# A change to a kernel

A Trainium2 kernel in raw Bass. Each change is traced through the code before it is run; then its result is given, and at the end why.

## The inputs

The reference program's inputs, by name, type and shape:

~~~text
x: float32 [64, 128, 384]
adj: float32 [64, 128, 128]
L0_gnn_W_left: float32 [2, 384, 384]
L0_gnn_W_right: float32 [2, 384, 384]
L0_gnn_W_lin: float32 [2, 384, 384]
L0_gnn_b_lin: float32 [2, 384]
L0_gnn_ln_a: float32 [2, 384]
L0_gnn_ln_b: float32 [2, 384]
L1_gnn_Wl: float32 [2, 384, 384]
L1_gnn_bl: float32 [2, 384]
L1_gnn_Ws: float32 [2, 384, 384]
L1_gnn_bs: float32 [2, 384]
L1_gnn_Wr: float32 [2, 384, 384]
L1_gnn_br: float32 [2, 384]
L1_gnn_ln_w: float32 [2, 384]
L1_gnn_ln_b: float32 [2, 384]
L2_gnn_Wq: float32 [384, 384]
L2_gnn_Wk: float32 [384, 384]
L2_gnn_Wv: float32 [384, 384]
L2_gnn_bv: float32 [384]
L2_gnn_Wo: float32 [384, 384]
L2_gnn_bo: float32 [384]
L3_gnn_W_left: float32 [384, 384]
L3_gnn_b_left: float32 [384]
L3_gnn_W_self: float32 [384, 384]
L3_gnn_b_self: float32 [384]
L3_gnn_W_right: float32 [384, 384]
L3_gnn_b_right: float32 [384]
L3_gnn_gamma: float32 [384]
L3_gnn_beta: float32 [384]
~~~

## The kernel

This version passes the check below. Parts that the changes do not touch are left out, as marked.

~~~python
from contextlib import ExitStack
import concourse.bass as bass
from concourse import mybir
F32 = mybir.dt.float32
F32R = mybir.dt.float32r
ALU = mybir.AluOpType
ACT = mybir.ActivationFunctionType
AX_X = mybir.AxisListType.X
B, S, H = 64, 128, 384
P = 128
KC = H // P
GB = 2
NIT = B // (2 * GB)
HE = H + 2
BN = 6
# ... lines 16 to 22 left out
    def sb(self, name, shape, dt=F32):
        return self.ctx.enter_context(self.nc.sbuf_tensor(self.prefix + name, [P] + shape, dt))
    def ps(self, name, shape):
        return self.ctx.enter_context(self.nc.psum_tensor(self.prefix + name, [P] + shape, F32))
    def sem(self, name):
        self.sems.append(self.nc.alloc_semaphore(self.prefix + name))
        return self.sems[-1]
class Shared:
    SLOTS = 6
    def __init__(self, nc, ctx):
        sb = lambda name, shape: ctx.enter_context(nc.sbuf_tensor(name, [P] + shape, F32))
# ... lines 34 to 40 left out
        self.xin = [sb(f"xin{p}", [GB, H]) for p in range(2)]
        self.adjin = [sb(f"adjin{p}", [GB, S]) for p in range(2)]
        self.o = [sb(f"o{p}", [GB, H]) for p in range(2)]
        self.x_loaded = [nc.alloc_semaphore(f"x_loaded{p}") for p in range(2)]
        self.adj_loaded = [nc.alloc_semaphore(f"adj_loaded{p}") for p in range(2)]
        self.stored = [nc.alloc_semaphore(f"stored{p}") for p in range(2)]
# ... lines 47 to 73 left out
def first(it):
    return isinstance(it, int) and it == 0
# ... lines 76 to 87 left out
def split_product(pe, out, his, los, rhis, rlos, first=True, close=True, late=None):
# ... lines 89 to 99 left out
def after(eng, sem, count):
    if not isinstance(count, int) or count > 0:
        eng.wait_ge(sem, count)
def gat_phase(nc, x_in, adj, b_lin, ln_a, ln_b, ln_a_cols, ln_b_cols, shared, weights, next_weights, next_adj, x_out, adj_t_out):
# ... lines 104 to 106 left out
    with ExitStack() as ctx:
# ... lines 108 to 120 left out
        xin, adjin, o = shared.xin, shared.adjin, shared.o
        x_loaded, adj_loaded, stored = shared.x_loaded, shared.adj_loaded, shared.stored
        base = shared.enter()
        xres = [m.sb(f"xres{p}", [GB, H]) for p in range(2)]
        adj_t = [m.sb(f"adj_t{p}", [GB, S]) for p in range(2)]
        masks = [m.sb(f"masks{p}", [GB, 2, S]) for p in range(2)]
        h_f = m.sb("h_f", [KC, GB, S])
        h_hi = [m.sb(f"h_hi{p}", [KC, GB, S], F32R) for p in range(2)]
        h_lo = [m.sb(f"h_lo{p}", [KC, GB, S], F32R) for p in range(2)]
# ... lines 130 to 153 left out
        ystats = m.sb("ystats", [GB, BN])
        ymv = [m.sb(f"ymv{p}", [GB, 2]) for p in range(2)]
        yv = m.sb("yv", [GB])
        yr = [m.sb(f"yr{p}", [GB]) for p in range(2)]
# ... lines 158 to 161 left out
        c_loaded = m.sem("c_loaded")
# ... lines 163 to 167 left out
        xin_free = [m.sem(f"xin_free{p}") for p in range(2)]
        tp_ready = m.sem("tp_ready")
        f_ready = m.sem("f_ready")
        hh_ready = m.sem("hh_ready")
        h_ready = m.sem("h_ready")
# ... lines 173 to 181 left out
        a_ready = m.sem("a_ready")
# ... lines 183 to 199 left out
        yst_ready = m.sem("yst_ready")
        ymv_ready = m.sem("ymv_ready")
        yv_ready = m.sem("yv_ready")
        yr_ready = m.sem("yr_ready")
        o_ready = m.sem("o_ready")
# ... lines 205 to 211 left out
        def next_of(it, k):
            return (it, (k + 1) // 2, (k + 1) % 2) if k < n - 1 else (it + 1, 0, 0)
# ... lines 214 to 265 left out
        def _(pool):
            pool.wait_ge(c_loaded, 16 * 6)
            def open_visit(it, l, p, v):
                if l == 0:
                    pool.wait_ge(adjt_ready, 2 * it + p + 1)
                    pool.sem_inc(pool_gate, 1)
                    pool.affine_select(out=masks[p][:, :, 0, :], in_=adj_t[p][:], compare_op=ALU.is_ge, fill=0.0,
                                       base=0, pattern=[[0, GB], [-1, S]], channel_multiplier=1)
                    pool.affine_select(out=masks[p][:, :, 1, :], in_=adjin[p][:], compare_op=ALU.is_gt, fill=0.0,
                                       base=0, pattern=[[0, GB], [1, S]], channel_multiplier=-1).then_inc(mask_ready, 1)
# ... lines 276 to 291 left out
            def half(it, k, has_prev, has_next):
                v = n * it + k
                pi, pl, pp = prev_of(it, k)
                ni, nl, np_ = next_of(it, k)
# ... lines 296 to 314 left out
        def _(act):
# ... lines 316 to 319 left out
            def open_visit(it, l, p, v):
                act.wait_ge(tp_ready, v + 1)
                if l == 0:
                    act.wait_ge(adjt_stored[p], 16 * it + 16)
                    act.activation(adj_t[p][:], tp[:, :, H:512], ACT.Copy).then_inc(adjt_ready, 1)
                    for b in range(GB):
                        i = act.activation(h_f[:, :, b, :], tp[:, b, 0:H].rearrange("p (c s) -> p c s", c=KC), ACT.Copy)
                else:
                    for c in range(KC):
                        i = act.activation(h_f[:, c], tp[:, :, c * P:(c + 1) * P], ACT.Relu,
                                           bias=b_cols[:, c:c + 1], scale=a_cols[:, c:c + 1])
                i.then_inc(f_ready, 1)
# ... lines 332 to 342 left out
            def keep_x(it, p, v):
                act.wait_ge(x_loaded[p], base + 16 * it + 16)
                act.wait_ge(tp_ready, v + 1)
                after(act, y_ready, 2 * it + p - 1)
                act.activation(xres[p][:], xin[p][:], ACT.Copy).then_inc(xin_free[p], 1)
# ... lines 348 to 352 left out
            def half(it, k, has_prev, has_next):
                v = n * it + k
                pi, pl, pp = prev_of(it, k)
                ni, nl, np_ = next_of(it, k)
# ... lines 357 to 378 left out
        def _(dve):
# ... lines 380 to 429 left out
            def out_stats(it, p):
                g = 2 * it + p
                dve.wait_ge(y_ready, g + 1)
                for b in range(GB):
                    dve.bn_stats(ystats[:, b], y[p][:, b]).then_inc(yst_ready, 1)
            def out_variance(it, p):
                g = 2 * it + p
                dve.wait_ge(yst_ready, GB * (g + 1))
                dve.sem_inc(dve_gate, 1)
                for b in range(GB):
                    dve.bn_aggr(ymv[p][:, b], ystats[:, b]).then_inc(ymv_ready, 1)
                dve.wait_ge(ymv_ready, GB * (g + 1))
                dve.tensor_scalar(yv[:].unsqueeze(2), ymv[p][:, :, 1:2], 1e-5, None, ALU.add).then_inc(yv_ready, 1)
            def output(it, p):
                g = 2 * it + p
                dve.wait_ge(yr_ready, g + 1)
                dve.wait_ge(stored[p], base + 16 * it + 16)
                for b in range(GB):
                    i = dve.tensor_scalar(o[p][:, b], y[p][:, b], ymv[p][:, b, 0:1], yr[p][:, b:b + 1],
                                          ALU.subtract, ALU.mult)
                i.then_inc(o_ready, 1)
            def half(it, k, has_prev, has_next):
                v = n * it + k
                pi, pl, pp = prev_of(it, k)
                ni, nl, np_ = next_of(it, k)
# ... lines 455 to 519 left out
        def _(pe):
            def open_visit(it, l, p, v):
                after(pe, f_ready, v)
                if l == 0:
                    pe.wait_ge(x_loaded[p], base + 16 * it + 16)
                    pe.wait_ge(adj_loaded[p], base + 16 * it + 16)
                    src = xin[p]
                else:
                    pe.wait_ge(tn_ready, v - 1)
                    src = tn
                for b in range(GB):
                    for c in range(KC):
                        i = pe.transpose(tp[:, b, c * P:(c + 1) * P], src[:, b, c * P:(c + 1) * P], ident[:])
                    if l == 0:
                        i = pe.transpose(tp[:, b, H:512], adjin[p][:, b], ident[:])
                i.then_inc(tp_ready, 1)
# ... lines 536 to 577 left out
            def half(it, k, has_prev, has_next):
                v = n * it + k
                l, p = k // 2, k % 2
                ni, nl, np_ = next_of(it, k)
# ... lines 582 to 592 left out
def digcn_phase(nc, x_in, adj_t, b_up, b_self, b_low, ln_g, ln_b, ln_g_cols, ln_b_cols, shared, next_weights, next_adj, x_out):
# ... lines 594 to 597 left out
    with ExitStack() as ctx:
# ... lines 599 to 608 left out
        xin, adjin, o = shared.xin, shared.adjin, shared.o
        x_loaded, adj_loaded, stored = shared.x_loaded, shared.adj_loaded, shared.stored
        base = shared.enter()
        xres = [m.sb(f"xres{p}", [GB, H]) for p in range(2)]
        adj_d = [m.sb(f"adj_d{p}", [GB]) for p in range(2)]
        masks = [m.sb(f"masks{p}", [GB, 2, S]) for p in range(2)]
        h_f = m.sb("h_f", [KC, GB, S])
        h_hi = [m.sb(f"h_hi{p}", [KC, GB, S], F32R) for p in range(2)]
        h_lo = [m.sb(f"h_lo{p}", [KC, GB, S], F32R) for p in range(2)]
# ... lines 618 to 624 left out
        mx = m.sb("mx", [GB])
        nb = m.sb("nb", [GB])
# ... lines 627 to 648 left out
        ystats = m.sb("ystats", [GB, BN])
        ymv = m.sb("ymv", [GB, 2])
        yv = m.sb("yv", [GB])
        yr = [m.sb(f"yr{p}", [GB]) for p in range(2)]
        ynm = [m.sb(f"ynm{p}", [GB]) for p in range(2)]
# ... lines 654 to 657 left out
        c_loaded = m.sem("c_loaded")
# ... lines 659 to 663 left out
        xin_free = [m.sem(f"xin_free{p}") for p in range(2)]
        tp_ready = m.sem("tp_ready")
        f_ready = m.sem("f_ready")
        hh_ready = m.sem("hh_ready")
        h_ready = m.sem("h_ready")
# ... lines 669 to 675 left out
        mx_ready = m.sem("mx_ready")
        nb_ready = m.sem("nb_ready")
# ... lines 678 to 684 left out
        a_ready = m.sem("a_ready")
# ... lines 686 to 701 left out
        yst_ready = m.sem("yst_ready")
        ymv_ready = m.sem("ymv_ready")
        yv_ready = m.sem("yv_ready")
        yr_ready = m.sem("yr_ready")
        ynm_ready = m.sem("ynm_ready")
        o_ready = m.sem("o_ready")
# ... lines 708 to 715 left out
        def next_of(it, k):
            return (it, (k + 1) // 2, (k + 1) % 2) if k < n - 1 else (it + 1, 0, 0)
# ... lines 718 to 761 left out
        def _(pool):
            def open_visit(it, l, p, v):
                if l == 0:
                    pool.wait_ge(adj_loaded[p], base + 16 * it + 16)
                    after(pool, au_ready, v - 1)
                    pool.sem_inc(pool_gate, 1)
                    pool.affine_select(out=masks[p][:, :, 0, :], in_=adjin[p][:], compare_op=ALU.is_gt, fill=0.0,
                                       base=0, pattern=[[0, GB], [-1, S]], channel_multiplier=1)
                    pool.affine_select(out=masks[p][:, :, 1, :], in_=adjin[p][:], compare_op=ALU.is_gt, fill=0.0,
                                       base=0, pattern=[[0, GB], [1, S]], channel_multiplier=-1).then_inc(mask_ready, 1)
# ... lines 772 to 803 left out
            def half(it, k, has_prev, has_next):
                v = n * it + k
                pi, pl, pp = prev_of(it, k)
                ni, nl, np_ = next_of(it, k)
# ... lines 808 to 827 left out
        def _(act):
# ... lines 829 to 832 left out
            def open_visit(l, v):
                act.wait_ge(tp_ready, v + 1)
                if l == 0:
                    for b in range(GB):
                        i = act.activation(h_f[:, :, b, :], tp[:, b, 0:H].rearrange("p (c s) -> p c s", c=KC), ACT.Copy)
                else:
                    for c in range(KC):
                        i = act.activation(h_f[:, c], tp[:, :, c * P:(c + 1) * P], ACT.Relu,
                                           bias=b_cols[:, c:c + 1], scale=g_cols[:, c:c + 1])
                i.then_inc(f_ready, 1)
# ... lines 843 to 854 left out
            def take_self(b, p, v):
                act.wait_ge(pj_ready, JOBS * v + LO_JOBS + b + 1)
                act.activation(vself[:, b], pj[:, (LO_JOBS + b) % RING, 0:H], ACT.Copy,
                               scale=dself[p][:, b:b + 1]).then_inc(self_taken, 1)
            def exps(it, l, p, v):
# ... lines 860 to 862 left out
                if l:
                    act.wait_ge(nb_ready, ML * 2 * it + 2 * (l - 1) + p + 1)
                for b in range(GB):
                    act.activation(e_s[:, b], us[:, 0, b], ACT.Exp, scale=1.0 / TEMPER,
                                   bias=nb[:, b:b + 1] if l else 0.0,
                                   accum_out=esum[p][:, b:b + 1]).then_inc(e_ready, 1)
            def take_transposed(it, l, p):
                c = ML * 2 * it + 2 * (l - 1) + p
                act.wait_ge(et_ready, c + 1)
                act.activation(e_t[:], us[:, 1], ACT.Copy).then_inc(et_taken, 1)
            def take_attention(v):
                act.wait_ge(au_ready, v + 1)
                act.activation(a_hi[:], au[:], ACT.Copy).then_inc(ah_ready, 1)
# ... lines 876 to 881 left out
            def keep_x(it, p, v):
                act.wait_ge(tp_ready, v + 1)
                after(act, y_ready, 2 * it + p - 1)
                act.activation(xres[p][:], xin[p][:], ACT.Copy).then_inc(xin_free[p], 1)
            def output(it, p):
                act.wait_ge(ynm_ready, 2 * it + p + 1)
                act.wait_ge(stored[p], base + 16 * it + 16)
                for b in range(GB):
                    i = act.activation(o[p][:, b], y[p][:, b], ACT.Identity, scale=yr[p][:, b:b + 1], bias=ynm[p][:, b:b + 1])
                i.then_inc(o_ready, 1)
            def half(it, k, has_prev, has_next):
                v = n * it + k
                pi, pl, pp = prev_of(it, k)
                ni, nl, np_ = next_of(it, k)
# ... lines 896 to 937 left out
            act.wait_ge(c_loaded, 16 * CONSTS)
            halves(act, L, half, last)
        @block.vector
        def _(dve):
            dve.memset(v_hi[:, :, :, H:HE].bitcast(F32), 1.0).then_inc(dconst, 1)
            dve.memset(v_lo[:, :, :, H:HE].bitcast(F32), 0.0).then_inc(dconst, 1)
            def split_weights(l):
                for w in range(3 * l, 3 * l + 3):
                    dve.wait_ge(w_hi_done, w + 1)
                    dve.tensor_tensor(w_lo[:, w], raw[:, w], w_hi[:, w].bitcast(F32), ALU.subtract).then_inc(w_ready, 1)
# ... lines 948 to 953 left out
            def open_visit(p, v):
                dve.wait_ge(hh_ready, v + 1)
                dve.tensor_tensor(h_lo[p][:], h_f[:], h_hi[p][:].bitcast(F32), ALU.subtract).then_inc(h_ready, 1)
            def row_max(it, l, p, v):
                c = ML * 2 * it + 2 * (l - 1) + p
                dve.wait_ge(us_ready, v + 1)
                dve.tensor_reduce(mx[:], us[:, 0], AX_X, ALU.max).then_inc(mx_ready, 1)
                dve.wait_ge(mx_ready, c + 1)
                dve.tensor_scalar(nb[:], mx[:], -1.0 / TEMPER, None, ALU.mult).then_inc(nb_ready, 1)
            def diagonal(it, p, v):
# ... lines 964 to 969 left out
                dve.tensor_tensor(dself[p][:], diag[:], adj_d[p][:], ALU.mult).then_inc(d_ready, 1)
            def take_f32(j, l, v):
                dve.wait_ge(pj_ready, JOBS * v + j + 1)
                dve.tensor_tensor(v_f[:, j // 2, j % 2], pj[:, j % RING, 0:H], v_bias[:, 3 * l + j % 2],
                                  ALU.add).then_inc(f32_taken, 1)
            def take_lo(j, v):
                dve.wait_ge(hi_ready, LO_JOBS * v + j + 1)
                dve.tensor_tensor(v_lo[:, j // 2, j % 2, 0:H], v_f[:, j // 2, j % 2],
                                  v_hi[:, j // 2, j % 2, 0:H].bitcast(F32), ALU.subtract).then_inc(lo_ready, 1)
            def take_attention(v):
                dve.wait_ge(ah_ready, v + 1)
                dve.tensor_tensor(a_lo[:], au[:], a_hi[:].bitcast(F32), ALU.subtract).then_inc(a_ready, 1)
            def close_sums(p, v):
                dve.wait_ge(cx_ready, v + 1)
                dve.scalar_tensor_tensor(part[:].unsqueeze(2), esum[p][:].unsqueeze(2), 1e-10, cx[:, :, H:H + 1],
                                         ALU.mult, ALU.add).then_inc(part_ready, 1)
                after(dve, tn_ready, v)
                for b in range(GB):
                    dve.wait_ge(own_ready, GB * v + b + 1)
                    dve.tensor_tensor(cn[:, b], cx[:, b, 0:H], own[:, b], ALU.add).then_inc(cn_ready, 1)
                dve.wait_ge(part_ready, v + 1)
                dve.tensor_tensor(den[:], part[:], dself[p][:], ALU.add).then_inc(den_ready, 1)
                dve.wait_ge(den_ready, v + 1)
                dve.scalar_tensor_tensor(dd[:], den[:], 1e-12, den[:], ALU.mult, ALU.mult).then_inc(dd_ready, 1)
            def close_stats(v):
                for b in range(GB):
                    dve.wait_ge(cn_ready, GB * v + b + 1)
                    dve.bn_stats(stats[:, b], cn[:, b]).then_inc(st_ready, 1)
            def close_variance(v):
                dve.wait_ge(st_ready, GB * (v + 1))
                dve.sem_inc(dve_gate, 1)
                for b in range(GB):
                    dve.bn_aggr(mv[:, b], stats[:, b]).then_inc(mv_ready, 1)
                dve.wait_ge(mv_ready, GB * (v + 1))
                dve.wait_ge(dd_ready, v + 1)
                dve.tensor_tensor(vs[:].unsqueeze(2), mv[:, :, 1:2], dd[:].unsqueeze(2), ALU.add).then_inc(vs_ready, 1)
            def shift(v):
                dve.wait_ge(rr_ready, v + 1)
                dve.scalar_tensor_tensor(nm[:].unsqueeze(2), mv[:, :, 0:1], -1.0, rr[:].unsqueeze(2), ALU.mult,
                                         ALU.mult).then_inc(nm_ready, 1)
            def residual(it, p):
                g = 2 * it + p
                after(dve, o_ready, g - 1)
                dve.wait_ge(xin_free[p], it + 1)
                dve.wait_ge(t3_ready, g + 1)
                dve.scalar_tensor_tensor(y[p][:], t3[:], 0.0, xres[p][:], ALU.max, ALU.add).then_inc(y_ready, 1)
            def out_stats(it, p):
                dve.wait_ge(y_ready, 2 * it + p + 1)
                for b in range(GB):
                    dve.bn_stats(ystats[:, b], y[p][:, b]).then_inc(yst_ready, 1)
            def out_variance(it, p):
                g = 2 * it + p
                dve.wait_ge(yst_ready, GB * (g + 1))
                dve.sem_inc(dve_gate, 1)
                for b in range(GB):
                    dve.bn_aggr(ymv[:, b], ystats[:, b]).then_inc(ymv_ready, 1)
                dve.wait_ge(ymv_ready, GB * (g + 1))
                dve.tensor_scalar(yv[:].unsqueeze(2), ymv[:, :, 1:2], 1e-5, None, ALU.add).then_inc(yv_ready, 1)
            def out_shift(it, p):
                g = 2 * it + p
                dve.wait_ge(yr_ready, g + 1)
                dve.scalar_tensor_tensor(ynm[p][:].unsqueeze(2), ymv[:, :, 0:1], -1.0, yr[p][:].unsqueeze(2), ALU.mult,
                                         ALU.mult).then_inc(ynm_ready, 1)
            def half(it, k, has_prev, has_next):
                v = n * it + k
                l, p = k // 2, k % 2
                pi, pl, pp = prev_of(it, k)
                ni, nl, np_ = next_of(it, k)
# ... lines 1038 to 1071 left out
            def last():
# ... lines 1073 to 1082 left out
                dve.tensor_tensor(t2[:], tn[:], g_row[:].unsqueeze(1).broadcast_to([P, GB, H]), ALU.mult).then_inc(t2_ready, 1)
                dve.wait_ge(t2_ready, g + 1)
                dve.tensor_tensor(t3[:], t2[:], b_row[:].unsqueeze(1).broadcast_to([P, GB, H]), ALU.add).then_inc(t3_ready, 1)
                residual(NIT - 1, 1)
                out_stats(NIT - 1, 1)
                out_variance(NIT - 1, 1)
                out_shift(NIT - 1, 1)
            adjacency_diagonal(0, 0, 0)
            open_visit(0, 0)
            split_weights(0)
            dve.wait_ge(c_loaded, 16 * CONSTS)
            halves(dve, L, half, last)
        @block.tensor
        def _(pe):
            def open_visit(it, l, p, v):
                if l == 0:
                    pe.wait_ge(x_loaded[p], base + 16 * it + 16)
                    src = xin[p]
                else:
                    pe.wait_ge(tn_ready, v - 1)
                    src = tn
                for b in range(GB):
                    for c in range(KC):
                        i = pe.transpose(tp[:, b, c * P:(c + 1) * P], src[:, b, c * P:(c + 1) * P], ident[:])
                i.then_inc(tp_ready, 1)
            def scores(v):
                pe.wait_ge(f_ready, v + 1)
                after(pe, e_ready, GB * v)
                for b in range(GB):
                    for c in range(KC):
                        i = pe.matmul(us[:, 0, b], h_f[:, c, b], h_f[:, c, b], start=(c == 0), stop=(c == KC - 1))
                i.then_inc(us_ready, 1)
            def transpose_exps(it, l, p, v):
                pe.wait_ge(e_ready, GB * (v + 1))
                after(pe, et_taken, ML * 2 * it + 2 * (l - 1) + p)
# ... lines 1118 to 1120 left out
            def project(j, it, l, p, v):
                if j == 0:
                    pe.wait_ge(h_ready, v + 1)
                if j in (1, 2):
                    after(pe, self_taken, GB * (v - 1) + j)
                else:
                    after(pe, f32_taken, LO_JOBS * v + (j - RING + 1 if j else 0))
                b, s = (j // 2, j % 2) if j < LO_JOBS else (j - LO_JOBS, 2)
                if first(it):
                    pe.wait_ge(w_ready, 3 * l + s + 1)
                w = 3 * l + s
                split_product(
                    pe, pj[:, j % RING, 0:H], [h_hi[p][:, c, b] for c in range(KC)], [h_lo[p][:, c, b] for c in range(KC)],
                    [w_hi[:, w, c] for c in range(KC)], [w_lo[:, w, c] for c in range(KC)]).then_inc(pj_ready, 1)
            def attend(v):
                after(pe, cn_ready, GB * v)
                pe.wait_ge(a_ready, v + 1)
                if first(v):
# ... lines 1139 to 1144 left out
            def half(it, k, has_prev, has_next):
                v = n * it + k
                l, p = k // 2, k % 2
                ni, nl, np_ = next_of(it, k)
# ... lines 1149 to 1155 left out
                if has_next:
                    open_visit(ni, nl, np_, v + 1)
                for j in range(4, JOBS):
                    project(j, it, l, p, v)
                attend(v)
            open_visit(0, 0, 0, 0)
            halves(pe, L, half, lambda: None)
def mha_phase(nc, x_in, adj, b_v, b_o, shared, next_weights, next_adj, x_out):
    n = 2
    HEADS = 12
    D = H // HEADS
    R = P // D
    SCALE = float(H) ** -0.5
    HJ = HEADS // 3
    with ExitStack() as ctx:
        m = Memory(nc, ctx, "mh_")
        raw, ident, mhalf_c = shared.raw, shared.ident, shared.mhalf_c
        w_count = list(shared.loads)
        w_hi = m.sb("w_hi", [4, KC, H], F32R)
        w_lo = m.sb("w_lo", [4, KC, H], F32R)
        bv_row = m.sb("bv_row", [H])
        bo_row = m.sb("bo_row", [H])
        xin, adjin, o = shared.xin, shared.adjin, shared.o
# ... lines 1179 to 1208 stand in the diff
        c_loaded = m.sem("c_loaded")
        w_hi_done = m.sem("w_hi_done")
        w_ready = m.sem("w_ready")
# ... lines 1212 to 1218 stand in the diff
        qk_taken = m.sem("qk_taken")
        v_done = m.sem("v_done")
# ... lines 1221 to 1232 stand in the diff
        p_ready = m.sem("p_ready")
        et_done = m.sem("et_done")
        et_taken = m.sem("et_taken")
        av_done = m.sem("av_done")
        oh_ready = m.sem("oh_ready")
        av_taken = m.sem("av_taken")
        wo_done = m.sem("wo_done")
        wo_taken = m.sem("wo_taken")
        yst_ready = m.sem("yst_ready")
# ... lines 1242 to 1247 stand in the diff
            return ra[:, (job + k) % 2, :]
        def e_bank(i):
            return rb[:, (i if i < 3 else i + 1) % 2, :]
        def v_bank():
            return rb[:, 1, :]
        def prev_of(it, k):
            return (it, 0) if k else (it - 1, 1)
        def next_of(it, k):
            return (it, 1) if k == 0 else (it + 1, 0)
        @block.sync
        def _(sp):
            def load_x(it, p, x=x_in, at=None):
                after(sp, xin_free[p], it)
                at = (2 * it + p) * GB if at is None else at
                sp.dma_start(xin[p][:], x[bass.ds(at, GB)].rearrange("b s h -> s b h")).then_inc(x_loaded[p], 16)
            def load_adj(it, p, a=adj, at=None):
                after(sp, a_ready, GB * R * (2 * it + p - 1))
                at = (2 * it + p) * GB if at is None else at
                sp.dma_start(adjin[p][:], a[bass.ds(at, GB)].rearrange("b s t -> s b t")).then_inc(adj_loaded[p], 16)
            def store(it, p):
                sp.wait_ge(o_ready, 2 * it + p + 1)
                g = (2 * it + p) * GB
                sp.dma_start(x_out[bass.ds(g, GB)].rearrange("b s h -> s b h"), o[p][:]).then_inc(stored[p], 16)
            sp.dma_start(bv_row[:], b_v.partition_broadcast(P)).then_inc(c_loaded, 16)
            sp.dma_start(bo_row[:], b_o.partition_broadcast(P)).then_inc(c_loaded, 16)
# ... lines 1273 to 1275 left out
            sp.wait_ge(w_ready, 4)
            shared.load(sp, next_weights)
            with sp.Fori(1, NIT - 1) as it:
                for p in range(2):
                    load_x(it + 1, p)
                    store(it - 1, p)
                    load_adj(it + 1, p)
            for p in range(2):
                sp.wait_ge(stored[p], base + 32)
                load_x(NIT, p, x_out, GB * p)
                store(NIT - 2, p)
                load_adj(NIT, p, next_adj, GB * p)
            for p in range(2):
                store(NIT - 1, p)
        @block.gpsimd
        def _(pool):
            def normalise(b, v):
                pool.wait_ge(rd_ready, GB * v + b + 1)
                for i in range(3):
# ... lines 1295 to 1317 stand in the diff
            def split_weights(*slots):
                for w in slots:
                    act.wait_ge(shared.loaded[w], 16 * w_count[w])
# ... lines 1321 to 1329 stand in the diff
                               ACT.Copy).then_inc(qk_taken, 1)
            def take_e(b, parts, v):
                for i in parts:
                    act.wait_ge(et_done, 3 * (GB * v + b) + i + 1)
                    act.activation(at[:, HJ * i:HJ * (i + 1)], e_bank(3 * b + i).rearrange("p (h s) -> p h s", h=HJ),
                                   ACT.Copy).then_inc(et_taken, 1)
            def take_o(b, k, v):
                act.wait_ge(av_done, GB * v + b + 1)
                act.activation(o_hi[:], a_bank(3 + 3 * b, k)[:, 0:H].rearrange("p (c s) -> p c s", c=KC),
                               ACT.Copy).then_inc(oh_ready, 1)
            def exps(part, b, v):
                if part == 0:
                    act.wait_ge(nb_ready, GB * v + b + 1)
# ... lines 1343 to 1356 stand in the diff
                    exps(2, 1, v - 1)
                    take_o(0, k, v - 1)
                    take_e(1, (0, 1, 2), v - 1)
                if has_next:
                    open_visit(0, v + 1, k)
                exps(0, 0, v)
                if has_prev:
                    take_o(1, k, v - 1)
                if has_next:
                    open_visit(1, v + 1, k)
                exps(1, 0, v)
                exps(2, 0, v)
            def last():
                v = n * NIT - 1
                exps(0, 1, v)
# ... lines 1372 to 1396 stand in the diff
            def scale_scores(it, b, p, v):
                dve.wait_ge(adj_loaded[p], base + 16 * it + 16)
                dve.wait_ge(sc_ready, GB * v + b + 1)
                for r in range(R):
                    dve.scalar_tensor_tensor(a_s[b][:, KC * r:KC * (r + 1)], sc[:, r, 0:KC * S].rearrange("p (c s) -> p c s", c=KC),
                                             SCALE, adjin[p][:, b].unsqueeze(1).broadcast_to([P, KC, S]),
# ... lines 1403 to 1427 stand in the diff
                                  o_hi[:].bitcast(F32), ALU.subtract).then_inc(av_taken, 1)
            def add_x(it, b, p, k, v):
# ... lines 1430 to 1477 stand in the diff
                    add_x(pi, 1, pp, k, v - 1)
# ... lines 1479 to 1508 stand in the diff
            def open_visit(it, b, p, v, k):
                if b == 0:
                    pe.wait_ge(x_loaded[p], base + 16 * it + 16)
# ... lines 1512 to 1518 stand in the diff
            def project_qk(c, k, v):
                if first(v):
                    pe.wait_ge(w_ready, 2)
                if c == 0:
                    pe.wait_ge(h_ready, GB * (v + 1))
                elif c == 1:
                    after(pe, wo_taken, GB * (v - 1))
                else:
                    pe.wait_ge(qk_taken, KC * v + 1)
                for w in range(2):
                    i = split_product(
                        pe, a_bank(c, k)[:, w * GB * S:(w + 1) * GB * S],
                        [w_hi[:, w, i, c * P:(c + 1) * P] for i in range(KC)],
                        [w_lo[:, w, i, c * P:(c + 1) * P] for i in range(KC)],
                        [h_hi[:, i].rearrange("p b s -> p (b s)") for i in range(KC)],
                        [h_lo[:, i].rearrange("p b s -> p (b s)") for i in range(KC)])
                i.then_inc(qk_done, 1)
            def project_v(b, v, has_prev):
                if has_prev:
                    pe.wait_ge(et_taken, 6 * (v - 1) + 3 * b + 2)
                else:
                    after(pe, v_taken, GB * v + b)
                if first(v):
                    pe.wait_ge(w_ready, 3)
                split_product(pe, v_bank()[:, 0:H], [h_hi[:, c, b] for c in range(KC)], [h_lo[:, c, b] for c in range(KC)],
                              [w_hi[:, 2, c] for c in range(KC)], [w_lo[:, 2, c] for c in range(KC)]).then_inc(v_done, 1)
            def scores(b, v):
                pe.wait_ge(qk_taken, KC * (v + 1))
                after(pe, a_ready, R * (GB * v + b))
                for c in range(KC):
                    for r in range(R):
# ... lines 1550 to 1552 left out
            def transpose_attention(b, parts, v, projects):
                for i in parts:
                    pe.wait_ge(p_ready, 3 * (GB * v + b) + i + 1)
                    if (b, i) == (0, 0):
                        after(pe, et_taken, 6 * v)
# ... lines 1558 to 1563 left out
                    for h in range(HJ):
                        t = pe.transpose(e_bank(3 * b + i)[:, h * S:(h + 1) * S], a_s[b][:, HJ * i + h], ident[:])
                    t.then_inc(et_done, 1)
            def attend(b, p, k, v, projects):
                pe.wait_ge(et_taken, 6 * v + 3 * b + 3)
                if b == 0:
                    if projects:
                        pe.wait_ge(qk_taken, KC * (v + 1) + 2)
                    else:
                        after(pe, wo_taken, GB * v)
                        after(pe, av_taken, GB * v)
                else:
                    pe.wait_ge(wo_taken, GB * v + 1)
                out = a_bank(3 + 3 * b, k)
                for c in range(KC):
                    for r in range(R):
                        h = R * c + r
# ... lines 1581 to 1583 left out
            def project_out(b, k, v, projects):
                pe.wait_ge(av_taken, GB * v + b + 1)
                if first(v):
# ... lines 1587 to 1589 left out
                split_product(pe, a_bank(4 + 4 * b, k)[:, 0:H], [o_hi[:, c] for c in range(KC)], [o_lo[:, c] for c in range(KC)],
                              [w_hi[:, 3, c] for c in range(KC)], [w_lo[:, 3, c] for c in range(KC)]).then_inc(wo_done, 1)
            def half(it, k, has_prev, has_next):
                v = n * it + k
                pi, pp = prev_of(it, k)
                ni, np_ = next_of(it, k)
# ... lines 1596 to 1603 left out
                if has_prev:
                    attend(0, pp, k, v - 1, True)
# ... lines 1606 to 1609 left out
                if has_next:
                    open_visit(ni, 0, np_, v + 1, k)
# ... lines 1612 to 1614 left out
                if has_prev:
                    attend(1, pp, k, v - 1, True)
# ... lines 1617 to 1675 left out
~~~

## The check

Each version is built for the chip and then run in the instruction-level simulator with its race detector on. The run must end, and the outputs must be finite and agree with the reference within bounds. A version can fail by a data race, a semaphore race, a deadlock, NaN or inf, wrong values, a read of memory that it has not written, or a refusal by the build. The simulator fills memory that was never written with NaN and refuses most reads of bytes that still belong to an earlier tile.

## Change 1, to the kernel above

~~~diff
--- before.py
+++ after.py
@@ -1179,30 +1179,28 @@
         x_loaded, adj_loaded, stored = shared.x_loaded, shared.adj_loaded, shared.stored
         base = shared.enter()
         xres = [m.sb(f"xres{p}", [GB, H]) for p in range(2)]
-        h_f = m.sb("h_f", [KC, GB, S])
         h_hi = m.sb("h_hi", [KC, GB, S], F32R)
         h_lo = m.sb("h_lo", [KC, GB, S], F32R)
         qk = m.sb("qk", [KC, 2, GB, S])
         v_s = [m.sb(f"v_s{p}", [GB, H]) for p in range(2)]
         a_s = [m.sb(f"a_s{b}", [HEADS, S]) for b in range(GB)]
         e_s = [m.sb(f"e_s{b}", [HEADS, S]) for b in range(GB)]
-        mx = [m.sb(f"mx{b}", [HEADS]) for b in range(GB)]
+        nb = [m.sb(f"nb{b}", [HEADS]) for b in range(GB)]
+        a_half = [m.sb(f"a_half{b}", [HEADS, S // 2]) for b in range(GB)]
         mn = [m.sb(f"mn{b}", [HEADS]) for b in range(GB)]
-        nb = [m.sb(f"nb{b}", [HEADS]) for b in range(GB)]
-        zero = [m.sb(f"zero{b}", [HEADS]) for b in range(GB)]
-        pad = [m.sb(f"pad{b}", [HEADS]) for b in range(GB)]
-        keep = [m.sb(f"keep{b}", [HEADS]) for b in range(GB)]
+        low = [m.sb(f"low{b}", [HEADS]) for b in range(GB)]
         esum = [m.sb(f"esum{b}", [HEADS]) for b in range(GB)]
         rec = m.sb("rec", [HEADS])
         rd = [m.sb(f"rd{b}", [HEADS]) for b in range(GB)]
         at = m.sb("at", [HEADS, S])
         o_hi = m.sb("o_hi", [KC, S], F32R)
         o_lo = m.sb("o_lo", [KC, S], F32R)
-        y = m.sb("y", [GB, H])
+        y = [m.sb(f"y{k}", [GB, H]) for k in range(n)]
         ystats = m.sb("ystats", [GB, BN])
-        ymv = m.sb("ymv", [GB, 2])
+        ymv = [m.sb(f"ymv{k}", [GB, 2]) for k in range(n)]
         yv = m.sb("yv", [GB])
         yr = m.sb("yr", [GB])
+        ynm = m.sb("ynm", [GB])
         ra = m.ps("ra", [2, 512])
         rb = m.ps("rb", [2, 512])
         sc = m.ps("sc", [R, 512])
@@ -1212,7 +1210,6 @@
         dve_gate = m.sem("dve_gate")
         xin_free = [m.sem(f"xin_free{p}") for p in range(2)]
         tp_ready = m.sem("tp_ready")
-        f_ready = m.sem("f_ready")
         hh_ready = m.sem("hh_ready")
         h_ready = m.sem("h_ready")
         qk_done = m.sem("qk_done")
@@ -1221,12 +1218,10 @@
         v_taken = m.sem("v_taken")
         sc_ready = m.sem("sc_ready")
         a_ready = m.sem("a_ready")
-        mx_ready = m.sem("mx_ready")
         nb_ready = m.sem("nb_ready")
+        half_ready = m.sem("half_ready")
         mn_ready = m.sem("mn_ready")
-        zero_ready = m.sem("zero_ready")
-        pad_ready = m.sem("pad_ready")
-        keep_ready = m.sem("keep_ready")
+        low_ready = m.sem("low_ready")
         e_ready = m.sem("e_ready")
         rec_ready = m.sem("rec_ready")
         rd_ready = m.sem("rd_ready")
@@ -1242,6 +1237,7 @@
         ymv_ready = m.sem("ymv_ready")
         yv_ready = m.sem("yv_ready")
         yr_ready = m.sem("yr_ready")
+        ynm_ready = m.sem("ynm_ready")
         o_ready = m.sem("o_ready")
         block = ctx.enter_context(nc.Block())
         def a_bank(job, k):
@@ -1295,23 +1291,42 @@
                     heads = slice(HJ * i, HJ * (i + 1))
                     pool.tensor_tensor(a_s[b][:, heads], e_s[b][:, heads],
                                        rd[b][:, heads].unsqueeze(2).broadcast_to([P, HJ, S]), ALU.mult).then_inc(p_ready, 1)
+            def halve(b, v):
+                pool.wait_ge(a_ready, R * (GB * v + b + 1))
+                pool.tensor_tensor(a_half[b][:], a_s[b][:, :, 0:S // 2], a_s[b][:, :, S // 2:S],
+                                   ALU.add).then_inc(half_ready, 1)
+            def keep_x(it, p, v):
+                pool.wait_ge(x_loaded[p], base + 16 * it + 16)
+                pool.wait_ge(tp_ready, GB * (v + 1))
+                after(pool, wo_taken, GB * (v - 1))
+                pool.tensor_tensor(xres[p][:], xin[p][:], bo_row[:].unsqueeze(1).broadcast_to([P, GB, H]),
+                                   ALU.add).then_inc(xin_free[p], 1)
             def out_norm(v):
                 pool.wait_ge(yv_ready, v + 1)
+                after(pool, ynm_ready, v)
                 pool.tensor_tensor(yr[:], yv[:], mhalf_c[:], ALU.pow).then_inc(yr_ready, 1)
             def half(it, k, has_prev, has_next):
                 v = n * it + k
+                ni, np_ = next_of(it, k)
                 if has_prev:
                     normalise(0, v - 1)
                 if not first(it):
                     out_norm(v - 2)
                 if has_prev:
+                    halve(1, v - 1)
                     normalise(1, v - 1)
+                halve(0, v)
+                if has_next:
+                    keep_x(ni, np_, v + 1)
             def last():
                 v = n * NIT - 1
                 normalise(0, v)
                 out_norm(v - 1)
+                halve(1, v)
                 normalise(1, v)
                 out_norm(v)
+            pool.wait_ge(c_loaded, 16 * 2)
+            keep_x(0, 0, 0)
             halves(pool, 1, half, last)
         @block.scalar
         def _(act):
@@ -1321,9 +1336,9 @@
                     act.activation(w_hi[:, w], raw[:, w], ACT.Copy).then_inc(w_hi_done, 1)
             def open_visit(b, v, k):
                 act.wait_ge(tp_ready, GB * v + b + 1)
-                after(act, h_ready, GB * (v - 1) + b + 1)
-                act.activation(h_f[:, :, b, :], a_bank(5 + 2 * b, k)[:, 0:H].rearrange("p (c s) -> p c s", c=KC),
-                               ACT.Copy).then_inc(f_ready, 1)
+                after(act, v_done, GB * v)
+                act.activation(h_hi[:, :, b, :], a_bank(5 + 2 * b, k)[:, 0:H].rearrange("p (c s) -> p c s", c=KC),
+                               ACT.Copy).then_inc(hh_ready, 1)
             def take_qk(c, k, v):
                 act.wait_ge(qk_done, KC * v + c + 1)
                 act.activation(qk[:, c], a_bank(c, k).rearrange("p (w b s) -> p w b s", w=2, b=GB),
@@ -1343,14 +1358,28 @@
                 for h in range(HJ * part, HJ * (part + 1)):
                     act.activation(e_s[b][:, h], a_s[b][:, h], ACT.Exp, bias=nb[b][:, h:h + 1],
                                    accum_out=esum[b][:, h:h + 1]).then_inc(e_ready, 1)
+            def out_variance(k, v):
+                act.wait_ge(ymv_ready, GB * (v + 1))
+                after(act, yr_ready, v)
+                act.activation(yv[:].unsqueeze(2), ymv[k][:, :, 1:2], ACT.Copy, bias=1e-5).then_inc(yv_ready, 1)
+            def output(it, p):
+                act.wait_ge(ynm_ready, 2 * it + p + 1)
+                act.wait_ge(stored[p], base + 16 * it + 16)
+                for b in range(GB):
+                    i = act.activation(o[p][:, b], y[p][:, b], ACT.Identity, scale=yr[:, b:b + 1], bias=ynm[:, b:b + 1])
+                i.then_inc(o_ready, 1)
             def half(it, k, has_prev, has_next):
                 v = n * it + k
+                if not first(it):
+                    out_variance(k, v - 2)
                 take_qk(0, k, v)
                 take_qk(1, k, v)
                 if has_prev:
                     take_e(0, (0, 1), v - 1)
                     exps(0, 1, v - 1)
                 take_qk(2, k, v)
+                if not first(it):
+                    output(it - 1, k)
                 if has_prev:
                     take_e(0, (2,), v - 1)
                     exps(1, 1, v - 1)
@@ -1372,25 +1401,23 @@
                 take_e(0, (0, 1, 2), v)
                 exps(1, 1, v)
                 exps(2, 1, v)
+                out_variance(0, v - 1)
                 take_o(0, 0, v)
                 take_e(1, (0, 1, 2), v)
+                output(NIT - 1, 0)
                 take_o(1, 0, v)
+                out_variance(1, v)
+                output(NIT - 1, 1)
             for b in range(GB):
                 open_visit(b, 0, -1)
             split_weights(0, 1, 2, 3)
             halves(act, 1, half, last)
         @block.vector
         def _(dve):
-            def open_visit(b, v):
-                dve.wait_ge(f_ready, GB * v + b + 1)
-                dve.tensor_copy(h_hi[:, :, b], h_f[:, :, b]).then_inc(hh_ready, 1)
+            def open_visit(b, v, k):
                 dve.wait_ge(hh_ready, GB * v + b + 1)
-                dve.tensor_tensor(h_lo[:, :, b], h_f[:, :, b], h_hi[:, :, b].bitcast(F32), ALU.subtract).then_inc(h_ready, 1)
-            def keep_x(it, p, v):
-                dve.wait_ge(x_loaded[p], base + 16 * it + 16)
-                dve.wait_ge(tp_ready, GB * (v + 1))
-                dve.tensor_tensor(xres[p][:], xin[p][:], bo_row[:].unsqueeze(1).broadcast_to([P, GB, H]),
-                                  ALU.add).then_inc(xin_free[p], 1)
+                dve.tensor_tensor(h_lo[:, :, b], a_bank(5 + 2 * b, k)[:, 0:H].rearrange("p (c s) -> p c s", c=KC),
+                                  h_hi[:, :, b].bitcast(F32), ALU.subtract).then_inc(h_ready, 1)
             def take_v(b, p, v):
                 dve.wait_ge(v_done, GB * v + b + 1)
                 dve.tensor_tensor(v_s[p][:, b], v_bank()[:, 0:H], bv_row[:], ALU.add).then_inc(v_taken, 1)
@@ -1403,25 +1430,21 @@
                                              ALU.mult, ALU.add).then_inc(a_ready, 1)
             def find_max(b, v):
                 dve.wait_ge(a_ready, R * (GB * v + b + 1))
-                dve.tensor_reduce(mx[b][:], a_s[b][:], AX_X, ALU.max).then_inc(mx_ready, 1)
-                dve.wait_ge(mx_ready, GB * v + b + 1)
-                dve.tensor_scalar(nb[b][:], mx[b][:], -1.0, None, ALU.mult).then_inc(nb_ready, 1)
+                dve.tensor_reduce(nb[b][:], a_s[b][:], AX_X, ALU.max, negate=True).then_inc(nb_ready, 1)
             def find_pads(b, v):
                 u = GB * v + b
-                dve.tensor_reduce(mn[b][:], a_s[b][:], AX_X, ALU.min).then_inc(mn_ready, 1)
+                dve.wait_ge(half_ready, u + 1)
+                dve.tensor_reduce(mn[b][:], a_half[b][:], AX_X, ALU.min).then_inc(mn_ready, 1)
                 dve.wait_ge(mn_ready, u + 1)
-                dve.tensor_scalar(zero[b][:], mn[b][:], 0.0, None, ALU.is_equal).then_inc(zero_ready, 1)
-                dve.wait_ge(zero_ready, u + 1)
-                dve.scalar_tensor_tensor(pad[b][:], mx[b][:], 0.0, zero[b][:], ALU.is_equal, ALU.mult).then_inc(pad_ready, 1)
-                dve.wait_ge(pad_ready, u + 1)
-                dve.tensor_scalar(keep[b][:], pad[b][:], -1.0, 1.0, ALU.mult, ALU.add).then_inc(keep_ready, 1)
+                dve.wait_ge(nb_ready, u + 1)
+                dve.tensor_tensor(low[b][:], nb[b][:], mn[b][:], ALU.min).then_inc(low_ready, 1)
             def sums(b, v):
                 u = GB * v + b
                 dve.wait_ge(e_ready, HEADS * (u + 1))
                 dve.reciprocal(rec[:], esum[b][:]).then_inc(rec_ready, 1)
                 dve.wait_ge(rec_ready, u + 1)
-                dve.wait_ge(keep_ready, u + 1)
-                dve.tensor_tensor(rd[b][:], rec[:], keep[b][:], ALU.mult).then_inc(rd_ready, 1)
+                dve.wait_ge(low_ready, u + 1)
+                dve.scalar_tensor_tensor(rd[b][:], low[b][:], 0.0, rec[:], ALU.is_lt, ALU.mult).then_inc(rd_ready, 1)
             def take_o(b, k, v):
                 dve.wait_ge(oh_ready, GB * v + b + 1)
                 dve.tensor_tensor(o_lo[:], a_bank(3 + 3 * b, k)[:, 0:H].rearrange("p (c s) -> p c s", c=KC),
@@ -1430,48 +1453,46 @@
                 u = GB * v + b
                 dve.wait_ge(wo_done, u + 1)
                 dve.wait_ge(xin_free[p], it + 1)
-                dve.tensor_tensor(y[:, b], a_bank(4 + 4 * b, k)[:, 0:H], xres[p][:, b], ALU.add).then_inc(wo_taken, 1)
-            def out_stats(b, v):
+                after(dve, o_ready, 2 * it + p - 1)
+                dve.tensor_tensor(y[p][:, b], a_bank(4 + 4 * b, k)[:, 0:H], xres[p][:, b], ALU.add).then_inc(wo_taken, 1)
+            def out_stats(b, p, v):
                 u = GB * v + b
                 dve.wait_ge(wo_taken, u + 1)
-                dve.bn_stats(ystats[:, b], y[:, b]).then_inc(yst_ready, 1)
+                dve.bn_stats(ystats[:, b], y[p][:, b]).then_inc(yst_ready, 1)
                 dve.wait_ge(yst_ready, u + 1)
                 dve.sem_inc(dve_gate, 1)
-                dve.bn_aggr(ymv[:, b], ystats[:, b]).then_inc(ymv_ready, 1)
-            def variance(v):
-                dve.wait_ge(ymv_ready, GB * (v + 1))
-                dve.tensor_scalar(yv[:].unsqueeze(2), ymv[:, :, 1:2], 1e-5, None, ALU.add).then_inc(yv_ready, 1)
-            def output(it, p):
+                dve.bn_aggr(ymv[p][:, b], ystats[:, b]).then_inc(ymv_ready, 1)
+            def out_shift(it, p):
                 g = 2 * it + p
                 dve.wait_ge(yr_ready, g + 1)
-                dve.wait_ge(stored[p], base + 16 * it + 16)
-                for b in range(GB):
-                    i = dve.tensor_scalar(o[p][:, b], y[:, b], ymv[:, b, 0:1], yr[:, b:b + 1], ALU.subtract, ALU.mult)
-                i.then_inc(o_ready, 1)
+                after(dve, o_ready, g)
+                dve.scalar_tensor_tensor(ynm[:].unsqueeze(2), ymv[p][:, :, 0:1], -1.0, yr[:].unsqueeze(2), ALU.mult,
+                                         ALU.mult).then_inc(ynm_ready, 1)
             def half(it, k, has_prev, has_next):
                 v = n * it + k
                 pi, pp = prev_of(it, k)
                 ni, np_ = next_of(it, k)
                 if has_prev:
                     find_pads(1, v - 1)
+                take_v(0, k, v)
+                if has_prev:
+                    sums(1, v - 1)
                 if not first(it):
-                    output(it - 1, k)
-                take_v(0, k, v)
-                if has_prev:
-                    sums(1, v - 1)
+                    out_shift(it - 1, k)
+                if has_prev:
                     take_o(0, k, v - 1)
                 scale_scores(it, 0, k, v)
                 find_max(0, v)
                 if has_prev:
                     add_x(pi, 0, pp, k, v - 1)
-                    out_stats(0, v - 1)
+                    out_stats(0, pp, v - 1)
                 take_v(1, k, v)
                 if has_next:
-                    open_visit(0, v + 1)
+                    open_visit(0, v + 1, k)
                 if has_prev:
                     take_o(1, k, v - 1)
                 if has_next:
-                    open_visit(1, v + 1)
+                    open_visit(1, v + 1, k)
                 find_pads(0, v)
                 sums(0, v)
                 if has_prev:
@@ -1479,30 +1500,25 @@
                 scale_scores(it, 1, k, v)
                 find_max(1, v)
                 if has_prev:
-                    out_stats(1, v - 1)
-                    variance(v - 1)
-                if has_next:
-                    keep_x(ni, np_, v + 1)
+                    out_stats(1, pp, v - 1)
             def last():
                 v = n * NIT - 1
                 find_pads(1, v)
-                output(NIT - 1, 0)
                 sums(1, v)
+                out_shift(NIT - 1, 0)
                 take_o(0, 0, v)
                 add_x(NIT - 1, 0, 1, 0, v)
-                out_stats(0, v)
+                out_stats(0, 1, v)
                 take_o(1, 0, v)
                 add_x(NIT - 1, 1, 1, 0, v)
-                out_stats(1, v)
-                variance(v)
-                output(NIT - 1, 1)
+                out_stats(1, 1, v)
+                out_shift(NIT - 1, 1)
             for b in range(GB):
-                open_visit(b, 0)
+                open_visit(b, 0, -1)
             for w in range(4):
                 dve.wait_ge(w_hi_done, w + 1)
                 dve.tensor_tensor(w_lo[:, w], raw[:, w], w_hi[:, w].bitcast(F32), ALU.subtract).then_inc(w_ready, 1)
             dve.wait_ge(c_loaded, 16 * 2)
-            keep_x(0, 0, 0)
             halves(dve, 1, half, last)
         @block.tensor
         def _(pe):
@@ -1512,7 +1528,7 @@
                     after(pe, qk_taken, KC * v)
                     after(pe, av_taken, GB * (v - 2) + 1)
                 else:
-                    pe.wait_ge(f_ready, GB * v + 1)
+                    pe.wait_ge(h_ready, GB * v + 1)
                 for c in range(KC):
                     i = pe.transpose(a_bank(5 + 2 * b, k)[:, c * P:(c + 1) * P], xin[p][:, b, c * P:(c + 1) * P], ident[:])
                 i.then_inc(tp_ready, 1)
~~~

### Trace

1. The hunks, in diff order.
   - Buffers: `h_f`, `mx`, `zero`, `pad`, `keep` go. `a_half`, `low`, `ynm` arrive. `y` and `ymv` become pairs.
   - Semaphores: `f_ready`, `mx_ready`, `zero_ready`, `pad_ready`, `keep_ready` go. `half_ready`, `low_ready`, `ynm_ready` arrive.
   - Pool: `halve`, `keep_x`, a new wait in `out_norm`, new order in `half` and `last`, and a `c_loaded` wait.
   - Scalar: `open_visit` writes `h_hi` from PSUM. `out_variance` and `output` are added to `half` and `last`.
   - Vector: `h_lo` reads PSUM, `find_max` negates, `find_pads` and `sums` are rewritten, `out_shift` replaces `output`, and `keep_x` leaves.
   - Tensor: the second transpose waits on `h_ready` in place of `f_ready`.

2. Could `h_hi` be overwritten while the matmuls of visit v read it? For visit v+1 the scalar engine executes `after(act, v_done, GB * v)` with the argument v+1, so it needs 2(v+1), which includes `project_v(1, v)`. Visit 0 needs 0 and has no earlier reader. At v=1 it needs 2. The Trainium skill's TensorE page says matmuls complete in program order. The vector read of `h_hi` ended before `h_ready`, on which `project_qk(0, ...)` waits. `h_lo` follows through `hh_ready`. The place of `project_v(1, v)` in the tensor `half` is left out.

3. Do the two transposes share a bank that the vector engine still reads? Jobs 5 and 7 have equal parity, so they do. With k=-1 both are `ra` bank 0. `pe.wait_ge(h_ready, GB * v + 1)` is met only after the vector read of b=0, which itself follows `hh_ready`. The bank is handed over in sequence.

4. `keep_x` on Pool reads `xin` and `bo_row`, both SBUF, so its operands are legal there. `pool.wait_ge(c_loaded, 16 * 2)` covers both row loads. For visit V, `after(pool, wo_taken, GB * (V - 1))` covers `add_x` of V-2, the last reader of that `xres[p]`: V=2 needs 2, V=31 needs 60. `tp_ready` at 2(V+1) covers the transposes before `xin_free` lets the next load in.

5. `halve` reads `a_s` after `a_ready` reaches 4(2v+b+1). Is `a_half[b]` rewritten too early? For the next visit `a_s[b]` is written by `scale_scores` after `find_pads(b)` on the in-order vector queue, so the `a_ready` count that `halve` needs comes after that read. `low[b]` waits on both `mn_ready` and `nb_ready`; `sums` waits on `low_ready`. The min of pair sums replaces an exact zero test; an all-zero row gives nb=0, mn=0, low=0 and factor 0. Other rows with a positive max give nb<0 and factor 1.

6. Output buffers. `ymv[k]` for visit v-2 matches parity k. `y[p]` is rewritten only after `o_ready` reaches w-1, the output of visit w-2. `ynm` is rewritten after `o_ready` reaches g. `yr` for visit v needs `yv_ready` v+1, and `out_variance(v)` stands after `output(v-1)` on the scalar queue, which the skill's PSUM page calls strict FIFO. The order of the data is kept; whether the waits can all be met is the next question.

7. Can `out_variance(k, v - 2)` at the head of the scalar `half` be met? It needs `ymv_ready` at 2(v-1), from `out_stats(1, ...)` at the end of vector half v-1, behind `scale_scores(1, v-1)`. That needs `scores(1, v-1)`. Since `take_qk(0, v)` rewrites `qk[:, 0]` with no wait except `qk_done`, those scores must stand before `project_qk(0, v)` on the tensor queue in a correct kernel, and so do not wait on this half. No cycle arises there.

8. Can `output(it - 1, k)` in the scalar `half` be met? Take v=2 (it=1, k=0). The new scalar order is: `out_variance(0, 0)`, `take_qk(0)`, `take_qk(1)`, `take_e(0, (0, 1), 1)`, `exps(0, 1, 1)`, `take_qk(2)`, `output(0, 0)`, `take_e(0, (2,), 1)`, `exps(1, 1, 1)`, `exps(2, 1, 1)`. `output(0, 0)` begins with `act.wait_ge(ynm_ready, 2 * it + p + 1)`, here 1.

9. Who raises `ynm_ready`? Only `out_shift`. The vector order at v=2 is `find_pads(1, 1)`, `take_v(0, 0, 2)`, `sums(1, 1)`, `out_shift(0, 0)`. The call `sums(1, 1)` has u = 2·1+1 = 3 and executes `dve.wait_ge(e_ready, HEADS * (u + 1))`, so it needs 48.

10. How far can `e_ready` get before `output(0, 0)`? The signature is `exps(part, b, v)`, with HJ=4 increments per call. Visit 0 gives 24 over its two b. `exps(0..2, 0, 1)` in half 1 give 12, total 36. `exps(0, 1, 1)` gives 4, total 40. The remaining 8 come from `exps(1, 1, 1)` and `exps(2, 1, 1)`, both queued behind `output(0, 0)`. The scalar engine therefore waits for `ynm_ready` 1, the vector engine for `e_ready` 48, and each one's increment stands behind the other's wait.

11. Could another source break the cycle? In the printed code, `e_ready` in this phase is raised only by the scalar `exps`, and `ynm_ready` only by `out_shift`. Neither queue reorders. The old vector `output` stood before `sums` and needed only `yr_ready`, which does not depend on `exps`. At general v the same gap holds: 24v is needed and 24v-8 is reachable. `last()` is sound, since both remaining `exps` calls precede `output(NIT - 1, 0)`, but it is never reached.

12. The cycle is met on every schedule at the first half with it ≥ 1 of the `mha_phase`, provided the earlier phases, which the diff does not touch, finish. No earlier race or wrong operand was found in the new code. The forecast is a hang between the scalar and vector queues.

Verdict before the run: it deadlocks (chance of passing: 3 in 100).

### Result

The version deadlocked.

~~~text
DeadlockException: Deadlock detected!
simulate(): machine quiescent with 9 timeline(s) still parked — deadlock:
  Core 0: DVE waits for ACT, ACT waits for DVE.
  The program has branches, so an instruction said to be still to come may never run.
  Core 0: DVE is stuck at I-7205 (Reciprocal, kernel.py:1444): mh_e_ready (Sem132) is 40 and must be >= 48. ACT I-6722 (Activation, kernel.py:1359) adds 1 on each pass of its loop, and ACT is stuck in that loop at I-10804; 107 more instructions would add to it.
  Core 0: ACT is stuck at I-10804 (FusedRegOps, just before kernel.py:1369): mh_ynm_ready (Sem147) is 0 and must be >= 1. DVE I-7217 (TensorScalarPtr, kernel.py:1469) would add 1, but comes 5 instructions after I-7205, where DVE is stuck; 5 more instructions would add to it.
  Core 0: PL is stuck at I-6474 (TensorTensor, kernel.py:1292): mh_rd_ready (Sem134) is 3 and must be >= 4. DVE I-7208 (TensorScalarPtr, kernel.py:1447) would add 1, but comes 2 instructions after I-7205, where DVE is stuck; 8 more instructions would add to it.
  Core 0: PE is stuck at I-8007 (RegisterAlu, just before kernel.py:1597): mh_et_taken (Sem137) is 8 and must be >= 9. ACT I-6714 (Activation, kernel.py:1349) adds 1 on each pass of its loop, and ACT is stuck in that loop at I-10804;
~~~

## Trying a fix

Steps 8 to 10 found it: DVE holds at `sums(1, 1)` with `mh_e_ready` 40 of 48, while ACT's `output(0, 0)` holds with `mh_ynm_ready` 0 of 1. `out_shift` needs no `exps` of that half, so it belongs before `sums`, where the old vector `output` preceded it too.

~~~diff
--- before.py
+++ after.py
@@ -1476,9 +1476,8 @@
                     find_pads(1, v - 1)
                 take_v(0, k, v)
-                if has_prev:
-                    sums(1, v - 1)
                 if not first(it):
                     out_shift(it - 1, k)
                 if has_prev:
+                    sums(1, v - 1)
                     take_o(0, k, v - 1)
                 scale_scores(it, 0, k, v)
~~~

`out_shift` now needs `yr_ready` from `out_norm(v - 2)`, which Pool reaches after `normalise(0, v - 1)` and ACT's early `out_variance`; neither needs `sums(1, v - 1)`. Its `o_ready` count comes from the preceding half. ACT can then pass `output` and finish `exps`. No buffer or count changes. The remaining risk is a race or wrong value in code past the hang, in halves that had not yet run. Chance of passing: 88 in 100.

The patched version passed the check.

The passing check confirms that the cycle is gone and bears out the forecast; a chip did not run the patched version. The patch cures the fault: `out_shift` runs before `sums(1, v - 1)`, and the scalar `output` keeps its place. The sums now stand behind the `yr_ready` wait too, but `find_pads(1, v - 1)` ahead of them already waits for `halve(1, v - 1)`, which Pool issues after `out_norm(v - 2)`. The order in `last()` needs no mending, as step 11 says.

## Why change 1 failed

The deciding rule comes from the code: an increment is queued behind a wait that depends on it. Before the change the scalar `half` had no wait for `ynm_ready`, and the vector `output` needed none of the `exps` that `sums` still lacked. The Trainium skill's PSUM page calls the ScalarE and VectorE queues strict FIFO, so a chip would hang too (not run).

The trace in hindsight. The forecast before the first run was right, and steps 8 to 10 decided it.

Step 11 is false in "needed only `yr_ready`": the old vector `output` also executed `dve.wait_ge(stored[p], base + 16 * it + 16)`. Its "does not depend on `exps`" is also too strong. On Pool, `out_norm(v - 2)` stands behind `normalise(0, v - 1)`, which waits for `rd_ready` from `sums(0, v - 1)` and so for `e_ready` 36 at v=2. Those 36 are issued before the 8 that are missing. Neither wait depends on the missing `exps`, so the finding stands, and the patched version relies on this.

Step 7 inferred the tensor order of `scores` and `project_qk` from left-out lines. The result settles its doubt for v=2, since the scalar engine got past `out_variance(0, 0)` to `output`; the patched version keeps that call. Step 2 left the place of `project_v` open; the failing run does not settle it, but the patched version has the same `v_done` wait and passed.

To carry over. When work with a cross-engine round trip is moved onto another in-order queue, take its wait back through the producer's queue, and through any queue that this one waits for, and check that no increment needed there stands behind the new wait on the waiting queue, starting at the first half that executes it (here v=2).
